# A change to a kernel

A Trainium2 kernel in raw Bass. Each change is traced through the code before it is run; then its result is given, and at the end why.

## The inputs

From the reference program:

~~~python
kernel_name = 'mk_flamingo_gated_d1_seqx_r4_4a05f3'
~~~

The reference program's inputs, by name, type and shape:

~~~text
x: float32 [16, 100, 256]
ctx_1024: float32 [16, 361, 256]
g_xattn: float32 [1]
g_ffn: float32 [1]
L0_xattn_Wq: float32 [256, 256]
L0_xattn_bq: float32 [256]
L0_xattn_Wk: float32 [256, 256]
L0_xattn_bk: float32 [256]
L0_xattn_Wv: float32 [256, 256]
L0_xattn_bv: float32 [256]
L0_xattn_Wh: float32 [256, 256]
L0_xattn_bh: float32 [256]
L0_ffn_norm_w: float32 [256]
L0_ffn_w1: float32 [1024, 256]
L0_ffn_w3: float32 [1024, 256]
L0_ffn_w2: float32 [256, 1024]
L0_ffn_gate_w: float32 [8, 256]
L0_ffn_a1: float32 [8, 16, 256]
L0_ffn_b1: float32 [8, 1024, 16]
L0_ffn_a3: float32 [8, 16, 256]
L0_ffn_b3: float32 [8, 1024, 16]
L0_ffn_a2: float32 [8, 16, 1024]
L0_ffn_b2: float32 [8, 256, 16]
~~~

## The kernel

This version passes the check below. Parts that the changes do not touch are left out, as marked.

~~~python
from contextlib import ExitStack
import concourse.bass as bass
from concourse import mybir
ALU = mybir.AluOpType
ACT = mybir.ActivationFunctionType
F32 = mybir.dt.float32
F32R = mybir.dt.float32r
U32 = mybir.dt.uint32
I32 = mybir.dt.int32
AX = mybir.AxisListType
B, S, D = 16, 100, 256
T, TP = 361, 362
H, DH = 16, 16
KT = D // 128
NQ = 4
T0 = [0, 121, 241]
TW = [121, 120, 120]
NT = len(T0)
UN = NQ * NT
VW = DH + 1
CS = 4 * S
# ... lines 22 to 28 left out
def program(nc, x, ctxT, g_x, g_f, wqT, bq, wkT, bk, wvT, bv, whT, bh,
            norm_w, w1T, w3T, w2T, agT, b1T, b3T, a2T, b2T, out):
    es = ExitStack()
    with es:
        sb = lambda n, s, d=F32: es.enter_context(nc.sbuf_tensor(n, s, d))
        sem = lambda n: es.enter_context(nc.semaphore(n))
        o_dram = nc.dram_tensor("o_dram", [B, H * S, DH], F32, kind="Internal").ap()
        v_dram = nc.dram_tensor("v_dram", [H * S, DH], F32, kind="Internal").ap()
        q_dram = nc.dram_tensor("q_dram", [2, 128, NC, 4 * KT * S], F32, kind="Internal").ap()
        xs = sb("xs", [S, B, D])
        ident = sb("ident", [128, 128])
# ... lines 40 to 78 left out
        sba = lambda n, s, d=F32: mid.enter_context(nc.sbuf_tensor(n, s, d))
        wst = sba("wst", [128, 2, KT, D])
        wkv = sba("wkv", [128, 2, 2, KT, D], F32R)
        craw = sba("craw", [128, 2, KT, TP])
        cth = sba("cth", [128, 2, 2, KT, TP], F32R)
        KS, QS = [None] * 3, [None] * 3
        KS[1] = sba("KS1", [97, 4, KT, TP], F32R)
        QS[1] = sba("QS1", [97, 4, 2, KT, S], F32R)
        kn = sba("kn", [128, 2, 2, KT, TP], F32R)
        for n in (2, 0):
            KS[n] = sba(f"KS{n}", [97, 4, KT, TP], F32R)
            QS[n] = sba(f"QS{n}", [97, 4, 2, KT, S], F32R)
        va = sba("va", [121, 3, NT, H, VW])
        pt = sba("pt", [121, UN, CS])
        wh = sba("wh", [128, KT, D])
        bqs = sba("bqs", [128, KT])
        bks = sba("bks", [128, KT])
# ... lines 96 to 102 stand in the diff
        xr = sba("xr", [S, D])
        ot = sba("ot", [128, KT, S])
        mid.close()
        w1h, w3h, b1h, b3h, a2h = [sb(n + "h", sh, F32R) for n, sh in shapes[0:5]]
        w2h = sb("w2h", [128, FT, D], F32R)
        agh = sb("agh", [128, KT, E_ + 2 * ER], F32R)
        tth, ttl, uth, utl, mk, wbT = [[None] * 2 for _ in range(6)]
        tth[0] = sb("tth0", [128, KT, CS], F32R)
        ttl[0] = sb("ttl0", [128, KT, CS], F32R)
# ... lines 112 to 127 left out
        with ExitStack() as half:
            zt = half.enter_context(nc.sbuf_tensor("zt", [ER, 2, CS], F32))
# ... lines 130 to 132 left out
        wbT[1] = sb("wbT1", [128, 2, CS])
        uth[1] = sb("uth1", [ER, 4, CS], F32R)
        utl[1] = sb("utl1", [ER, 4, CS], F32R)
        ps = [es.enter_context(nc.psum_tensor(f"bank{i}", [128, 512], F32)) for i in range(8)]
        pS, pT, pO, pP = ps[0:2], ps[2:5], ps[5], ps[6:8]
        pY, pU, pZ = ps[0:2], ps[2:4], ps[4:6]
        later = NC - 1
        bG = [ps[6]] + [ps[6]] * later
        bU = [(ps[1], ps[0])] + [(ps[7], ps[6])] * later
# ... lines 142 to 148 stand in the diff
        lo_f, hi_f = slice(0, FT // 2), slice(FT // 2, FT)
        pieces = [(ag[:], agh[:], agl[:])]
        for cs, fs in ((lo_half, lo_f), (hi_half, hi_f)):
# ... lines 152 to 158 stand in the diff
                 "pe_u a_uh d_ul pe_ix d_mk p_md pe_w a_wb d_u0 p_u1 pe_h1 pe_h3 a_sil d_hb d_aw a_awh p_awl d_aws a_sh p_sl "
                 "pe_z d_zt d_zm pe_fy pe_b2 a_fo d_fo pe_out f_out").split()
        m = {n: sem("s_" + n) for n in names}
        QD = 6 * 16
        kst = [[sem(f"s_kst{i}_{g}") for g in range(4)] for i in range(3)]
        klst = [[sem(f"s_klst{i}_{g}") for g in range(4)] for i in range(3)]
        q_first = sem("s_q_first")
        x_half = sem("s_x_half")
        ones_in = sem("s_ones_in")
# ... lines 168 to 172 left out
        ctx_sw = [sem(f"s_ctx_sw{i}") for i in range(2)]
# ... lines 174 to 176 left out
        def wait(eng, name, value):
            s = m[name] if isinstance(name, str) else name
            if isinstance(value, int) and value <= 0:
                return
            eng.wait_ge(s, value)
        STEPS = range(-2, B + 2)
        has_k = lambda i: 0 <= i + 2 < B
        has_s = lambda i: 0 <= i + 1 < B
        has_c = lambda i: 0 <= i + 3 < B
        has_u = lambda i: 0 <= i < B
        has_o = lambda i: 0 <= i - 1 < B
        has_y = lambda i: 0 <= i - 1 <= B
        @block.sync
        def _(sp):
# ... lines 191 to 193 left out
            sp.dma_start(wq[:], wqT).then_inc(m["wq_in"], 16)
            sp.dma_start(bqs[:], bq).then_inc(m["wq_in"], 16)
# ... lines 196 to 199 left out
            sp.wait_ge(m["ones"], 1)
# ... lines 201 to 207 left out
            def body(i):
                if i == -2:
# ... lines 210 to 214 left out
                    sp.wait_ge(m["zero"], 3)
                    sp.wait_ge(q_first, 32)
                    src = q_dram[0].rearrange("(g o p) c s -> o p g c s", g=4, o=2)
                    for row in (0, 64):
                        for odd in range(2):
                            sp.dma_start(QS[0][row + DH * odd:row + DH * odd + DH, :, odd, :, :].rearrange("p g j s -> p g (j s)").bitcast(F32),
# ... lines 221 to 226 left out
                if i == -1:
# ... lines 228 to 235 left out
                    sp.dma_start(v_dram.rearrange("(h s) d -> h s d", h=H), spread(bv.rearrange("(h o d) -> h o d", h=H, o=1), 1, S)).then_inc(m["w_in"], 16)
                    sp.dma_start(wh[:], whT).then_inc(m["w_in"], 16)
                if has_o(i):
                    wait(sp, "dve_on", i)
                    sp.dma_start(o_dram[i - 1].rearrange("(h s) d -> s h d", h=H), on[:]).then_inc(m["xo"], 16)
                if has_k(i) and i >= 0:
                    wait(sp, "pe_st", i * UN)
                    sp.wait_ge(m["pe_s"], i * H + H)
                    sp.wait_ge(m["act_kh"], KT * (i + 3))
                    k_stack(i + 2, 0)
                if has_k(i) and i >= 0:
                    for g in range(1, 4):
                        k_stack(i + 2, g)
                if i == 0:
                    sp.wait_ge(m["w_in"], 2 * 16)
                    sp.dma_start(xr[:], v_dram.rearrange("(r c) d -> r (c d)", c=H)).then_inc(m["xi"], 16)
                if has_o(i):
                    wait(sp, "xo", 16 * i)
                    wait(sp, "pe_onT", i)
                    sp.dma_start(xr[:], o_dram[i - 1].rearrange("(r c) d -> r (c d)", c=H)).then_inc(m["xi"], 16)
# ... lines 256 to 262 left out
        def _(pool):
            nc.gpsimd.memset(ident[:], 0.0).then_inc(m["ident_ok"], 1)
            pool.wait_ge(m["ident_ok"], 1)
            nc.gpsimd.affine_select(out=ident[:], in_=ident[:], compare_op=ALU.not_equal, fill=1.0, base=0,
                                    pattern=[[-1, 128]], channel_multiplier=1).then_inc(m["ident_ok"], 1)
            nc.gpsimd.iota(erow_i[:], pattern=[[0, 1]], base=0, channel_multiplier=1).then_inc(m["iota_ok"], 1)
            for n in range(3):
                nc.gpsimd.memset(QS[n][:].bitcast(F32), 0.0).then_inc(m["zero"], 1)
# ... lines 271 to 273 left out
            def ctx_low(b):
                if b == 1:
                    pool.wait_ge(m["ctx_ha"], 1)
                else:
                    pool.wait_ge(m["ctx_h"], b if b else 1)
                nc.gpsimd.tensor_tensor(cth[:, b % 2, 1], craw[:, b % 2], cth[:, b % 2, 0].bitcast(F32), ALU.subtract).then_inc(m["ctx_l"], 1)
            def q_load(b, row, hl):
                src = q_dram[hl].rearrange("(g o p) c s -> o p g c s", g=4, o=2)[:, :, :, b // 4, b % 4 * KT * S:(b % 4 + 1) * KT * S]
                for odd in range(2):
                    pool.dma_start(QS[b % 3][row + DH * odd:row + DH * odd + DH, :, odd, :, :].rearrange("p g j s -> p g (j s)").bitcast(F32),
                                   src[odd]).then_inc(qst[b % 3], 16)
            def ctx_load(b):
                wait(pool, "ctx_l", b - 1)
                pool.dma_start(craw[:, b % 2, :, 0:T], ctxT[b]).then_inc(ctx_sw[b % 2], 16)
# ... lines 288 to 303 left out
            pool.wait_ge(m["zero"], 3)
            pool.wait_ge(q_first, 32)
            src = q_dram[1].rearrange("(g o p) c s -> o p g c s", g=4, o=2)
            for odd in range(2):
                pool.dma_start(QS[0][32 + DH * odd:32 + DH * odd + DH, :, odd, :, :].rearrange("p g j s -> p g (j s)").bitcast(F32),
# ... lines 309 to 312 left out
            def body(i):
# ... lines 314 to 317 left out
                if i >= -1 and has_k(i):
                    wait(pool, "pe_st", i * UN)
# ... lines 320 to 323 left out
                if 2 <= i < B:
                    pool.wait_ge(m["xn_ok"], B - 2)
                    pool.wait_ge(m["tbh_ok"], 1)
                    for b in range(i - 2, B if i == B - 1 else i - 1):
                        nc.gpsimd.tensor_tensor(xs[:, b, :], xs[:, b, :], tbh[:], ALU.add).then_inc(m["xb_ok"], 1)
                if i >= 0 and has_k(i):
                    wait(pool, "pe_st", i * UN)
                    wait(pool, "pe_s", i * H + H)
                    k_stack_low(i + 2)
                if i >= -1 and has_c(i):
# ... lines 334 to 336 left out
                if i == -1:
                    pool.dma_start(bhs[:], spread(bh.rearrange("(o d) -> o d", o=1), 0, S)).then_inc(m["sm_in"], 16)
                    pool.dma_start(gx[:], spread(g_x.rearrange("(o d) -> o d", o=1), 0, 128)).then_inc(m["sm_in"], 16)
                    pool.dma_start(gf[:], spread(g_f.rearrange("(o d) -> o d", o=1), 0, 128)).then_inc(m["sm_in"], 16)
                    pool.dma_start(nw[:], norm_w).then_inc(m["sm_in"], 16)
# ... lines 342 to 393 left out
        def _(act):
            act.dma_start(xs[:, 2:4, :], x[2:4].rearrange("b s d -> s b d")).then_inc(x_half, 16)
            act.dma_start(wst[:, 0], wkT).then_inc(m["wk_in"], 16)
            act.dma_start(craw[:, 0, :, 0:T], ctxT[0]).then_inc(ctx_in[0], 16)
            act.dma_start(bks[:], bk).then_inc(m["wk_in"], 16)
            act.dma_start(wst[:, 1], wvT).then_inc(m["wv_in"], 16)
            act.dma_start(craw[:, 1, :, 0:T], ctxT[1]).then_inc(ctx_in[1], 16)
            def high_w(w):
                wait(act, ("wk_in", "wv_in")[w], (32, 16)[w])
                nc.scalar.activation(wkv[:, w, 0], wst[:, w], ACT.Copy).then_inc(m["wkv_h"], 1)
            def ctx_high():
# ... lines 405 to 410 stand in the diff
                                     (pT[2], pO)[n % 2][:, 0:2 * KT * S].rearrange("p (b k s) -> p b k s", b=2, k=KT),
                                     ACT.Copy).then_inc(m["xnT_ok"], 1)
            def q_high(c, j):
                act.wait_ge(m["q_mm"], c * KT + j + 1)
                wait(act, q_out[c % 2], 32 * (c // 2))
                if c == 2:
                    act.wait_ge(q_first, 32)
                nc.scalar.activation(qn[:, c % 2, 0, :, j, :], pT[j][:, 0:CS].rearrange("p (b s) -> p b s", b=4), ACT.Identity, bias=bqs[:, j:j + 1]).then_inc(m["q_h"], 1)
            def q_store(c):
# ... lines 420 to 422 left out
            def k_high(b, j):
                act.wait_ge(m["pe_k"], KT * b + j + 1)
                if j == 0 and b > 1:
                    for g in range(4):
                        wait(act, kst[(b - 2) % 3][g], stacked(32, b - 2, (b - 2) % 3))
                nc.scalar.activation(kn[:, b % 2, 0, j, :], pP[(1, 0)[j]][:, 0:TP], ACT.Identity,
                                     bias=bks[:, j:j + 1]).then_inc(m["act_kh"], 1)
            def v_out(b, t):
                bank = (pS[0], pS[1], pT[2])[t] if b == 0 else pP[1] if b == 1 and t == 1 else pP[0]
                act.wait_ge(m["pe_v"], NT * b + t + 1)
# ... lines 433 to 449 stand in the diff
                act.wait_ge(m["pe_st"], n + 1)
                wait(act, "pe_pv", n - UN + 1)
                nc.scalar.activation(pt[0:TW[t], u, :], pT[u % 3][0:TW[t], 0:CS], ACT.Exp,
                                     scale=float(DH) ** -0.5).then_inc(m["act_e"], 1)
            def normed(c):
                act.wait_ge(m["xnT_t"], 2 * c - 2)
                act.wait_ge(m["nmr_ok"], 3)
                act.wait_ge(m["xn_ok"], 6)
                for b in range(4 * c, 4 * c + 4):
                    nc.scalar.activation(xn[:, b % 8, :], xs[:, b, :], ACT.Identity, bias=nmr[:, b:b + 1],
                                         scale=rstd[:, b:b + 1]).then_inc(m["xn_ok"], 1)
            def rooted(n, b0, b1):
                act.wait_ge(m["st3"], n + 1)
                nc.scalar.activation(rstd[:, b0:b1], rv[:, b0:b1], ACT.Sqrt).then_inc(m["rstd_ok"], 1)
            rooted(0, 0, 4)
            act.wait_ge(m["nmr_ok"], 1)
            for b in range(2, 4):
                nc.scalar.activation(xn[:, b, :], xs[:, b, :], ACT.Identity, bias=nmr[:, b:b + 1], scale=rstd[:, b:b + 1]).then_inc(m["xn1_ok"], 1)
# ... lines 468 to 471 left out
            act.wait_ge(m["wq_in"], 32)
# ... lines 473 to 477 left out
            act.wait_ge(m["va_ok"], 1)
# ... lines 479 to 483 left out
            ctx_high()
            q_high(1, 0)
            q_high(1, 1)
            rooted(2, 8, B)
            k_high(1, 0)
            k_high(1, 1)
            normed(2)
            turned(4)
            turned(5)
# ... lines 493 to 498 stand in the diff
            turned(6)
            turned(7)
            nc.scalar.activation(warm_e[:], nmr[:, 0:1], ACT.Exp).then_inc(m["exp_ok"], 1)
            q_high(3, 0)
            q_high(3, 1)
            v_out(1, 2)
            def w_high(p):
                whole_w, high, low = pieces[p]
                if p == 0:
                    act.wait_ge(m["fw_in"], 11 * 16)
                    act.wait_ge(m["pe_v"], NT * B)
                    act.wait_ge(m["pe_st"], (B - 2) * UN)
                nc.scalar.activation(high, whole_w, ACT.Copy).then_inc(m["a_w"], 1)
# ... lines 512 to 516 left out
            def tokens_high(n, j):
                act.wait_ge(m["pe_t1"], 2 * n + j + 1)
                if n == 0:
                    act.wait_ge(m["pe_st"], (B - 2) * UN)
                bank = pX[n][j]
                nc.scalar.activation(tth[n % 2][:, j], bank[:, 0:CS], ACT.Copy, scale=nw[:, j:j + 1]).then_inc(m["a_tth"], 1)
# ... lines 523 to 525 left out
            def u_high(n, a):
                act.wait_ge(m["pe_u"], 2 * n + a + 1)
                nc.scalar.activation(uTh[:, a], bU[n][a][:, 0:CS], ACT.Copy).then_inc(m["a_uh"], 1)
            def weight_rows(n):
                act.wait_ge(m["pe_w"], n + 1)
                for slot in range(2):
                    nc.scalar.activation(wbT[n % 2][:, slot], bW[n][slot][:, 0:CS], ACT.Copy).then_inc(m["a_wb"], 1)
# ... lines 533 to 537 left out
            def slot_high(g, slot):
                act.wait_ge(m["d_aw"], 2 * g + slot + 1)
                wait(act, "pe_z", g - 1)
                nc.scalar.activation(awh[:, g % 2, slot], hb[:, slot], ACT.Copy).then_inc(m["a_awh"], 1)
            def sum_high(g):
                act.wait_ge(m["d_aws"], g + 1)
                wait(act, "pe_fy", g - 1)
                nc.scalar.activation(awsh[:, g % 2], aws[:], ACT.Copy).then_inc(m["a_sh"], 1)
            def out_half(c):
                act.wait_ge(m["pe_b2"], 2 * c + 1)
                nc.scalar.activation(fo[:, 0], pY[0][:, 0:CS], ACT.Copy).then_inc(m["a_fo"], 1)
            def body(i):
                b = i + 2
                if has_o(i):
# ... lines 552 to 558 stand in the diff
                expo(i, 1)
                if has_k(i):
                    k_high(b, 1)
                expo(i, 2)
                if i == B - 2:
                    w_high(0)
                expo(i, 3)
                expo(i, 4)
                expo(i, 5)
                if has_k(i):
                    wait(act, "pe_pv", i * UN)
                    v_out(b, 0)
# ... lines 571 to 591 stand in the diff
                    nc.scalar.activation(tgx[:], gx[:], ACT.Tanh).then_inc(m["tg_ok"], 1)
                    nc.scalar.activation(tgf[:], gf[:], ACT.Tanh).then_inc(m["tgf_ok"], 1)
                if i == 1:
                    q_store(3)
                if i == B - 3:
                    for k in range(4):
                        normed_x(0, k)
                if i == B - 2:
# ... lines 600 to 606 stand in the diff
                act.wait_ge(m["pe_pv"], i * UN)
                act.wait_ge(m["pe_oT"], i - 1)
                nc.scalar.activation(osb[:].rearrange("p q s -> p (q s)"), pO[:, 0:CS], ACT.Copy).then_inc(m["act_o"], 1)
                w_high(4)
                expo(i, 3)
                expo(i, 4)
                expo(i, 5)
                u_high(0, 0)
                u_high(0, 1)
                expo(i, 6)
                expo(i, 7)
                expo(i, 8)
                halves_of_weight(0)
                w_high(5)
                expo(i, 9)
# ... lines 622 to 627 left out
            act.wait_ge(m["pe_pv"], B * UN)
            act.wait_ge(m["pe_oT"], B - 1)
            nc.scalar.activation(osb[:].rearrange("p q s -> p (q s)"), pO[:, 0:CS], ACT.Copy).then_inc(m["act_o"], 1)
# ... lines 631 to 659 left out
        def _(dve):
            nc.vector.memset(va[:, :, :, :, DH:VW], 1.0).then_inc(m["va_ok"], 1)
            nc.vector.memset(craw[:, :, :, T:TP], 0.0).then_inc(m["craw_ok"], 1)
            nc.vector.memset(KS[0][96:97].bitcast(F32), 1.0).then_inc(m["ones"], 1)
            def ctx_high(b):
                if b == 0:
                    dve.wait_ge(ctx_in[0], 16)
                else:
                    dve.wait_ge(ctx_sw[b % 2], 16 * (b // 2))
                    dve.wait_ge(m["pe_v"], NT * (b - 1))
                nc.vector.tensor_copy(cth[:, b % 2, 0], craw[:, b % 2]).then_inc(m["ctx_h"], 1)
            def stat(c):
                dve.wait_ge(x_in[c], 16)
                for b in range(4 * c, 4 * c + 4):
                    if b == 2:
                        dve.wait_ge(x_half, 16)
                    nc.vector.bn_stats(stats[:, b, :], xs[:, b, :]).then_inc(m["st0"], 1)
            def spread_of(n, b0, b1):
                dve.wait_ge(m["st0"], b1)
                for b in range(b0, b1):
                    nc.vector.bn_aggr(mv[:, b, :], stats[:, b, :]).then_inc(m["st1"], 1)
                dve.wait_ge(m["st1"], b1)
                nc.vector.tensor_scalar(rv[:, b0:b1], mv[:, b0:b1, 1], LN_EPS, None, ALU.add).then_inc(m["st2"], 1)
                dve.wait_ge(m["st2"], n + 1)
                nc.vector.reciprocal(rv[:, b0:b1], rv[:, b0:b1]).then_inc(m["st3"], 1)
            def shift_of(n, b0, b1):
                dve.wait_ge(m["rstd_ok"], n + 1)
                nc.vector.scalar_tensor_tensor(nmr[:, b0:b1], mv[:, b0:b1, 0], -1.0, rstd[:, b0:b1], ALU.mult, ALU.mult).then_inc(m["nmr_ok"], 1)
                dve.wait_ge(m["nmr_ok"], n + 1)
            def normed(b0, b1):
                for b in range(b0, b1):
                    nc.vector.tensor_scalar(xn[:, b % 8, :], xs[:, b, :], rstd[:, b:b + 1], nmr[:, b:b + 1],
                                            ALU.mult, ALU.add).then_inc(m["xn_ok"], 1)
# ... lines 693 to 697 left out
            def k_low(b, j):
# ... lines 699 to 702 left out
                nc.vector.scalar_tensor_tensor(kn[:, b % 2, 1, j, :], pP[(1, 0)[j]][:, 0:TP], bks[:, j:j + 1],
# ... lines 704 to 750 left out
            def weights_of_two(n):
                dve.wait_ge(m["a_th"], n + 1)
                for slot, half in ((0, 0.5), (1, -0.5)):
                    nc.vector.tensor_scalar(pk[:, 2 + slot], th[:], half, 0.5, ALU.mult, ALU.add).then_inc(m["d_wk"], 1)
# ... lines 755 to 796 left out
            def added(c, pair):
                dve.wait_ge(m["pe_out"], 2 * c + pair + 1)
                xb = xs[:, 4 * c + 2 * pair:4 * c + 2 * pair + 2, :].rearrange("p b d -> p (b d)")
                nc.vector.scalar_tensor_tensor(xb, ps[6 + pair][0:S, 0:2 * D], tgf[0:S, :], xb, ALU.mult, ALU.add).then_inc(m["f_out"], 1)
            def shares(i):
                dve.wait_ge(m["pe_oT"], i)
                o3 = pP[1][0:S, :].rearrange("p (h c) -> p h c", c=32)
                nc.vector.reciprocal(rz[:].rearrange("p (h o) -> p h o", o=1), o3[:, :, DH:VW]).then_inc(m["dve_rz"], 1)
            def quotient(i):
                o3 = pP[1][0:S, :].rearrange("p (h c) -> p h c", c=32)
                dve.wait_ge(m["dve_rz"], i)
                wait(dve, "xo", 16 * (i - 1))
                nc.vector.tensor_tensor(on[:], o3[:, :, 0:DH], spread(rz[:].rearrange("p (h o) -> p h o", o=1), 2, DH),
                                        ALU.mult).then_inc(m["dve_on"], 1)
            def turned_o(i):
                dve.wait_ge(m["pe_onT"], i)
                nc.vector.tensor_copy(ot[:].rearrange("p k s -> p (k s)"), pP[1][:, 0:KT * S]).then_inc(m["dve_ot"], 1)
            def first_sum(i):
                dve.wait_ge(m["pe_y"], i)
                wait(dve, "xb_ok", i - 1)
                nc.vector.scalar_tensor_tensor(xs[:, i - 2, :], pP[1][0:S, 0:D], tgx[0:S, :], xs[:, i - 2, :],
                                               ALU.mult, ALU.add).then_inc(m["dve_x1"], 1)
# ... lines 819 to 826 stand in the diff
            nc.vector.tensor_scalar(erow_s[:], erow_i[:], 4, None, ALU.logical_shift_right).then_inc(m["erow_s"], 1)
            dve.wait_ge(m["erow_s"], 1)
            nc.vector.tensor_copy(erow[:], erow_s[:]).then_inc(m["erow_ok"], 1)
            dve.wait_ge(m["erow_ok"], 1)
            stat(0)
            spread_of(0, 0, 4)
            shift_of(0, 0, 4)
            normed(0, 2)
            ctx_high(0)
            stat(1)
            dve.wait_ge(m["wq_in"], 32)
# ... lines 838 to 851 left out
            head(0, 0)
            head(0, 1)
            spread_of(2, 8, B)
            head(0, 2)
            head(0, 3)
            shift_of(2, 8, B)
            k_low(1, 0)
            head(0, 4)
            head(0, 5)
            k_low(1, 1)
            head(0, 6)
            head(0, 7)
            q_low(2, 0)
            head(0, 8)
            q_low(2, 1)
            head(0, 9)
            ctx_high(2)
            head(0, 10)
            head(0, 11)
            head(0, 12)
            q_low(3, 0)
            head(0, 13)
            q_low(3, 1)
            head(0, 14)
            head(0, 15)
            def body(i):
                b = i + 2
                head(i + 1, 0)
# ... lines 880 to 894 stand in the diff
                head(i + 1, 8)
                if i == B - 2:
                    tokens_low(0, 0)
                head(i + 1, 9)
                head(i + 1, 10)
                head(i + 1, 11)
                if has_y(i):
                    turned_o(i)
                head(i + 1, 12)
# ... lines 904 to 911 stand in the diff
                    dve.wait_ge(m["pe_y"], 1)
                    dve.wait_ge(m["tg_ok"], 1)
                    nc.vector.tensor_tensor(bhs[:], pP[1][0:S, 0:D], bhs[:], ALU.add).then_inc(m["bh_ok"], 1)
                    dve.wait_ge(m["bh_ok"], 1)
                    nc.vector.tensor_scalar(tbh[:], bhs[:], tgx[0:S, :], None, ALU.mult).then_inc(m["tbh_ok"], 1)
                elif has_y(i):
                    first_sum(i)
                if 0 <= i - 3 < 11:
# ... lines 920 to 998 left out
        def _(pe):
            mm = nc.tensor.matmul
            pe.wait_ge(m["ident_ok"], 2)
            def turn(n):
                if n == 1:
                    pe.wait_ge(m["xn1_ok"], 2)
                else:
                    pe.wait_ge(m["xn_ok"], 2 * n + 2 if n == 0 else 2 * n)
                if n == 2:
                    pe.wait_ge(m["act_v"], 3)
                wait(pe, "xnT_ok", n - 1)
                for k in range(2):
                    for j in range(KT):
                        last = nc.tensor.transpose((pT[2], pO)[n % 2][:, (k * KT + j) * S:(k * KT + j + 1) * S],
                                                   xn[:, (2 * n + k) % 8, j * 128:(j + 1) * 128], ident[0:S, 0:S])
                last.then_inc(m["xnT_t"], 1)
            def q_proj(c, j):
                if j == 0:
                    pe.wait_ge(m["wq_in"], 32)
                    pe.wait_ge(m["xnT_ok"], 2 * c + 2)
# ... lines 1019 to 1029 left out
            def k_part(b, j, p0, p1):
                for p in range(p0, p1):
                    (hw, hc), k = TERMS[p // KT], p % KT
                    last = mm(pP[(1, 0)[j]][:, 0:TP], wkv[:, 0, hw, k, j * 128:(j + 1) * 128],
                              cth[:, b % 2, hc, k, :], start=p == 0, stop=p == 5)
                if p1 == 6:
                    last.then_inc(m["pe_k"], 1)
            def v_proj(b, t):
                v_part(b, t, 0, 6)
            def v_part(b, t, p0, p1):
                bank = (pS[0], pS[1], pT[2])[t] if b == 0 else pP[1] if b == 1 and t == 1 else pP[0]
                for p in range(p0, p1):
                    (hw, hc), k = TERMS[p // KT], p % KT
                    last = mm(bank[0:TW[t], 0:D], cth[:, b % 2, hc, k, T0[t]:T0[t] + TW[t]],
                              wkv[:, 1, hw, k, :], start=p == 0, stop=p == 5)
                if p1 == 6:
                    last.then_inc(m["pe_v"], 1)
            def s_head(b, h):
                n = b * H + h
                g, j = h // 4, h % 4 // 2
                if h == 0:
                    if b == 0:
                        pe.wait_ge(qs0, 64)
                    wait(pe, qst[b % 3], stacked(QD, b, b % 3) - (64 if b % 3 == 0 else 0))
                if h % 4 == 0:
                    wait(pe, kst[b % 3][g], stacked(32, b, b % 3))
                    wait(pe, klst[b % 3][g], stacked(16, b, b % 3))
                if b == 0 and h < 2:
                    pe.wait_ge(m["act_v"], h + 1)
# ... lines 1059 to 1075 stand in the diff
                              KS[b % 3][:, q, j, T0[t]:T0[t] + TW[t]],
                              QS[b % 3][:, q, :, j, :], start=True, stop=True)
                last.then_inc(m["pe_st"], 1)
            def pv_unit(b, u):
                n = b * UN + u
# ... lines 1081 to 1086 stand in the diff
                    last = mm(pO[32 * g:32 * g + VW, q * S:(q + 1) * S], va[0:TW[t], b % 3, t, 4 * q + g, :],
                              pt[0:TW[t], u, g * S:(g + 1) * S], start=t == 0, stop=t == NT - 1)
                last.then_inc(m["pe_pv"], 1)
            def o_turn(i):
# ... lines 1091 to 1097 stand in the diff
                    last = nc.tensor.transpose(pP[1][0:S, q * 128:(q + 1) * 128], osb[:, q, :], ident[:])
# ... lines 1099 to 1105 stand in the diff
                    wait(pe, "dve_x1", i - 2)
                wait(pe, "xi", 16 * i)
                for j in range(KT):
                    last = nc.tensor.transpose(pP[1][:, j * S:(j + 1) * S],
                                               xr[:, j * 128:(j + 1) * 128], ident[0:S, 0:S])
                last.then_inc(m["pe_onT"], 1)
            def y_proj(i):
                wait(pe, "dve_ot", i)
                if i == 1:
                    pe.wait_ge(m["w_in"], 2 * 16)
                for k in range(KT):
                    last = mm(pP[1][0:S, 0:D], ot[:, k, :], wh[:, k, :], start=k == 0, stop=k == KT - 1)
                last.then_inc(m["pe_y"], 1)
            tt, ut, agw = (tth, ttl), (uth, utl), (agh, agl)
            def token_turn(n, j):
# ... lines 1121 to 1127 stand in the diff
                    pe.wait_ge(m["dve_x1"], B)
                else:
                    pe.wait_ge(m["f_out"], 2 * (n - 1))
                pe.wait_ge(m["a_tx"], 4 * n + 4)
                for k in range(4):
                    last = nc.tensor.transpose(bank[:, k * S:(k + 1) * S], tx[:, k, j * 128:(j + 1) * 128], ident[0:S, 0:S])
                last.then_inc(m["pe_t1"], 1)
            def gate(n):
                if n == 0:
                    pe.wait_ge(m["p_w"], 1)
                    pe.wait_ge(m["dve_s"], H * B)
                pe.wait_ge(m["d_ttl"], 2 * n + 2)
                for k in range(4):
                    for t, (hw, hc) in enumerate(TERMS):
                        for j in range(KT):
                            last = mm(bG[n][0:S, k * E_:(k + 1) * E_], tt[hc][n % 2][:, j, k * S:(k + 1) * S],
                                      agw[hw][:, j, 0:E_], start=t + j == 0, stop=t + j == 3)
                last.then_inc(m["pe_g"], 1)
            def u_proj(n):
                for a in range(2):
# ... lines 1148 to 1154 stand in the diff
                                      tt[hc][n % 2][:, j, :], start=t + j == 0, stop=t + j == 3)
                    last.then_inc(m["pe_u"], 1)
            def index_turn(n):
                pe.wait_ge(m["d_ul"], 2 * n + 2)
                pe.wait_ge(m["d_ix"], n + 1)
                for slot in range(2):
                    for k in range(4):
                        last = nc.tensor.transpose(bI[n][slot][:, k * S:(k + 1) * S], spread(pk[:, slot, k:k + 1], 1, 128), ident[0:S, 0:S])
                last.then_inc(m["pe_ix"], 1)
            def weight_turn(n):
                pe.wait_ge(m["d_mk"], 2 * n + 2)
                pe.wait_ge(m["d_wk"], 2 * n + 2)
                for slot in range(2):
                    for k in range(4):
                        last = nc.tensor.transpose(bW[n][slot][:, k * S:(k + 1) * S], spread(pk[:, 2 + slot, k:k + 1], 1, 128), ident[0:S, 0:S])
                last.then_inc(m["pe_w"], 1)
            def up(g, a):
                c, f = g // FT, g % FT
                fs = slice(f * 128, (f + 1) * 128)
                if g == 0:
                    pe.wait_ge(m["act_e"], B * UN)
# ... lines 1176 to 1202 left out
            def low(g):
                c, f = g // FT, g % FT
                if g == 0:
                    pe.wait_ge(m["act_o"], B)
# ... lines 1207 to 1219 left out
            def down(g, half):
                c, f = g // FT, g % FT
                ds = slice(half * 128, (half + 1) * 128)
                if f == 0 and c:
                    pe.wait_ge(m[("a_fo", "d_fo")[half]], c)
                if half == 0:
# ... lines 1226 to 1232 left out
                for t, (hw, hc) in enumerate(TERMS):
                    last = mm(pY[half][:, 0:CS], (w2h, w2l)[hw][:, f, ds], (awsh, awsl)[hc][:, g % 2], start=f + t == 0, stop=False)
                if half:
                    last.then_inc(m["pe_fy"], 1)
            def down_low(c):
                pe.wait_ge(m["d_zm"], c + 1)
                for half in range(2):
                    mm(pY[half][:, 0:CS], b2s[:, half * 128:(half + 1) * 128], zm[:], start=False, stop=True).then_inc(m["pe_b2"], 1)
            def out_turn(c):
# ... lines 1242 to 1244 left out
                for k in range(4):
                    for half in range(2):
                        col = k % 2 * D + half * 128
                        last = nc.tensor.transpose(ps[6 + k // 2][0:S, col:col + 128], fo[:, half, k * S:(k + 1) * S], ident[:])
                    if k % 2:
                        last.then_inc(m["pe_out"], 1)
            for _ in range(34):
                nc.tensor.transpose(pP[0][:, 0:128], ident[:], ident[:])
# ... lines 1253 to 1266 left out
            s_head(0, 0)
            s_head(0, 1)
            pe.wait_ge(m["dve_kl"], 1)
            k_proj(1, 0)
            s_head(0, 2)
            s_head(0, 3)
            pe.wait_ge(m["dve_kl"], 2)
            k_proj(1, 1)
            s_head(0, 4)
            s_head(0, 5)
            s_head(0, 6)
            turn(4)
            turn(5)
            s_head(0, 7)
            q_proj(2, 0)
            s_head(0, 8)
            pe.wait_ge(m["dve_kl"], 3)
# ... lines 1284 to 1294 stand in the diff
            turn(7)
            q_proj(3, 0)
            s_head(0, 13)
            q_proj(3, 1)
            s_head(0, 14)
            pe.wait_ge(m["act_v"], 4)
            v_proj(1, 2)
            s_head(0, 15)
            pe.wait_ge(ones_in, 32)
            pe.wait_ge(m["xnT_ok"], 2 * NC)
            pe.wait_ge(m["q_l"], KT * NC + KT)
            def body(i):
# ... lines 1307 to 1390 stand in the diff
                gate(0)
                st_unit(i, 3)
                st_unit(i, 4)
                st_unit(i, 5)
                pv_unit(i, 0)
                pv_unit(i, 1)
                pv_unit(i, 2)
                o_turn(i)
                u_proj(0)
                st_unit(i, 6)
                st_unit(i, 7)
                st_unit(i, 8)
                pv_unit(i, 3)
# ... lines 1404 to 1406 left out
                st_unit(i, 9)
                st_unit(i, 10)
                st_unit(i, 11)
# ... lines 1410 to 1412 left out
                on_turn(i)
# ... lines 1414 to 1421 left out
            for g in range(NC * FT):
# ... lines 1423 to 1442 left out
                if g < 2:
                    on_turn(B + g)
# ... lines 1445 to 1497 left out
~~~

## The check

Each version is built for the chip and then run in the instruction-level simulator with its race detector on. The run must end, and the outputs must be finite and agree with the reference within bounds. A version can fail by a data race, a semaphore race, a deadlock, NaN or inf, wrong values, a read of memory that it has not written, or a refusal by the build. The simulator fills memory that was never written with NaN and refuses most reads of bytes that still belong to an earlier tile. The race detector takes semaphore waits and drains, with what follows from them, as order. Queue order serves between TensorE's matmuls and transposes, except in the row-tile case below; on another engine it does not order a compute instruction's write after an earlier compute instruction's read, whatever the distance. It also counts as data races, when nothing orders them, two engines on one PSUM bank and 32-partition quadrant, reads included; two matmuls from different row tiles of one tiling mode into one bank and quadrant; and two Pool instructions in which different Q7 cores both read or both write the same 16 partitions, the cores being counted from each operand's start partition. A wait on an engine's compute instruction covers its earlier compute instructions. Most reads of SBUF or PSUM bytes last written under another tensor's name are refused, padding included.

## Change 1, to the kernel above

~~~diff
--- before.py
+++ after.py
@@ -96,7 +96,6 @@
         bhs = sba("bhs", [S, D])
         tbh = sba("tbh", [S, D])
         nmax = sba("nmax", [S, H])
-        crow = sba("crow", [H // 2, 2, S], F32R)
         osb = sba("osb", [128, NQ, S])
         rz = sba("rz", [S, H])
         on = sba("on", [S, H, DH])
@@ -142,7 +141,7 @@
         bI = [(ps[6], ps[1])] + [(ps[6], ps[7])] * later
         bW = [(ps[0], ps[6])] + [(ps[6], ps[7])] * later
         pX = [(ps[6], ps[6])] + [ps[6:8]] * later
-        row_bank = lambda b, half: ps[0] if (b, half) == (B - 1, 1) else pP[(1, 0)[half]]
+        row_bank = lambda b, g: ps[0] if (b, g) == (B - 1, 2) else (pP[1] if b == 0 else pO, pP[1], pP[0], pO)[g]
         TERMS = ((0, 0), (1, 0), (0, 1))
         up_w, up_b = ((w1h, w1l), (w3h, w3l)), ((b1h, b1l), (b3h, b3l))
         lo_half, hi_half = slice(0, F // 2), slice(F // 2, F)
@@ -152,7 +151,7 @@
             pieces += [(w1[:, :, cs], w1h[:, :, cs], w1l[:, :, cs]), (w3[:, :, cs], w3h[:, :, cs], w3l[:, :, cs]),
                        (b1s[:, cs], b1h[:, cs], b1l[:, cs]), (b3s[:, cs], b3h[:, cs], b3l[:, cs]),
                        (a2[:, fs], a2h[:, fs], a2l[:, fs]), (w2[:, fs], w2h[:, fs], w2l[:, fs])]
-        names = ("wq_in wk_in wv_in w_in sm_in cr_a cr_b exp_ok xo xi zero craw_ok ident_ok st0 st1 st2 st3 rstd_ok nmr_ok xb_ok xn_ok xn1_ok xnT_t xnT_ok ones va_ok "
+        names = ("wq_in wk_in wv_in w_in sm_in exp_ok xo xi zero craw_ok ident_ok st0 st1 st2 st3 rstd_ok nmr_ok xb_ok xn_ok xn1_ok xnT_t xnT_ok ones va_ok "
                  "q_mm q_h q_l tg_ok bh_ok tbh_ok wkv_h wkv_l ctx_ha ctx_h ctx_l pe_k act_kh dve_kl pe_v act_v "
                  "pe_cT act_c pe_s dve_s pe_st act_e pe_pv act_o pe_oT dve_rz dve_on pe_onT dve_ot pe_y dve_x1 done "
                  "fw_in iota_ok erow_s erow_ok tgf_ok g0 g1 nw a_w p_w a_tx pe_t1 a_tth d_ttl pe_g d_lg d_max d_idx d_dm d_ix a_th d_wk "
@@ -405,6 +404,10 @@
                 act.wait_ge(ctx_in[1], 16)
                 act.wait_ge(m["craw_ok"], 1)
                 nc.scalar.activation(cth[:, 1, 0], craw[:, 1], ACT.Copy).then_inc(m["ctx_ha"], 1)
+            def ctx_high_of(b):
+                act.wait_ge(ctx_sw[b % 2], 16 * (b // 2))
+                act.wait_ge(m["pe_v"], NT * (b - 1))
+                nc.scalar.activation(cth[:, b % 2, 0], craw[:, b % 2], ACT.Copy).then_inc(m["ctx_h"], 1)
             def turned(n):
                 act.wait_ge(m["xnT_t"], n + 1)
                 nc.scalar.activation(xnT[:, :, 2 * n * S:2 * (n + 1) * S].rearrange("p k (b s) -> p b k s", b=2),
@@ -433,17 +436,10 @@
                 nc.scalar.activation(va[0:TW[t], b % 3, t, :, 0:DH],
                                      bank[0:TW[t], 0:D].rearrange("p (h d) -> p h d", h=H),
                                      ACT.Copy).then_inc(m["act_v"], 1)
-            def row_out(b, half):
-                row_copy(b, half)
-                row_send(b, half)
-            def row_copy(b, half):
-                act.wait_ge(m["pe_cT"], 2 * b + half + 1)
-                wait(act, ("cr_a", "cr_b")[half], 16 * b)
-                nc.scalar.activation(crow[:, half, :], row_bank(b, half)[0:H // 2, 0:S], ACT.Copy).then_inc(m["act_c"], 1)
-            def row_send(b, half):
-                act.wait_ge(m["act_c"], 2 * b + half + 1)
-                act.dma_start(QS[b % 3][96:97, 2 * half:2 * half + 2, :, :, :].rearrange("o a b c d -> o (a b c d)").bitcast(F32),
-                              crow[:, half, :].bitcast(F32)).then_inc(m[("cr_a", "cr_b")[half]], 16)
+            def row_out(b, g):
+                act.wait_ge(m["pe_cT"], 4 * b + g + 1)
+                nc.scalar.activation(QS[b % 3][96:97, g, :, :, :].rearrange("o b c d -> o (b c d)"), row_bank(b, g)[0:1, 0:CS],
+                                     ACT.Copy).then_inc(m["act_c"], 1)
             def expo(b, u):
                 n = b * UN + u
                 t = u % NT
@@ -493,6 +489,7 @@
             q_high(2, 0)
             row_out(0, 0)
             q_high(2, 1)
+            row_out(0, 1)
             v_out(1, 0)
             normed(3)
             v_out(1, 1)
@@ -552,7 +549,8 @@
                     wait(act, "pe_pv", i * UN)
                     wait(act, "pe_oT", i - 1)
                     nc.scalar.activation(osb[:].rearrange("p q s -> p (q s)"), pO[:, 0:CS], ACT.Copy).then_inc(m["act_o"], 1)
-                row_out(i, 1)
+                row_out(i, 2)
+                row_out(i, 3)
                 expo(i, 0)
                 if has_k(i):
                     k_high(b, 0)
@@ -571,21 +569,23 @@
                 if i == B - 2:
                     tokens_high(0, 0)
                 expo(i, 6)
-                row_copy(i + 1, 0)
+                row_out(i + 1, 0)
                 expo(i, 7)
+                row_out(i + 1, 1)
                 if has_k(i):
                     v_out(b, 1)
                 if i == B - 2:
                     w_high(1)
                 expo(i, 8)
                 expo(i, 9)
-                row_send(i + 1, 0)
                 if i == B - 2:
                     tokens_high(0, 1)
                 expo(i, 10)
                 expo(i, 11)
                 if has_k(i):
                     v_out(b, 2)
+                if has_c(i):
+                    ctx_high_of(i + 3)
                 if i == 0:
                     q_store(2)
                     act.wait_ge(m["sm_in"], 4 * 16)
@@ -600,7 +600,8 @@
                     w_high(2)
                     w_high(3)
             def last_step(i):
-                row_out(i, 1)
+                row_out(i, 2)
+                row_out(i, 3)
                 expo(i, 0)
                 expo(i, 1)
                 expo(i, 2)
@@ -819,8 +820,8 @@
             def head(b, h):
                 n = b * H + h
                 dve.wait_ge(m["pe_s"], n + 1)
-                if h % 8 == 0:
-                    wait(dve, "pe_cT", 2 * b - 1 + h // 8)
+                if h % 4 == 0:
+                    wait(dve, "pe_cT", 4 * b - 3 + h // 4)
                 pos = h // 4 * 4 + h % 2 * 2 + h % 4 // 2
                 nc.vector.tensor_reduce(nmax[:, pos:pos + 1], pS[h % 2][0:S, 0:T], AX.X, ALU.max, negate=True).then_inc(m["dve_s"], 1)
             dve.wait_ge(m["iota_ok"], 1)
@@ -880,15 +881,15 @@
                 head(i + 1, 1)
                 head(i + 1, 2)
                 head(i + 1, 3)
+                head(i + 1, 4)
                 if has_k(i):
                     k_low(b, 0)
-                head(i + 1, 4)
                 head(i + 1, 5)
                 if has_k(i):
                     k_low(b, 1)
+                head(i + 1, 6)
                 if has_o(i):
                     shares(i)
-                head(i + 1, 6)
                 head(i + 1, 7)
                 if has_o(i):
                     quotient(i)
@@ -904,8 +905,6 @@
                 if i == B - 2:
                     tokens_low(0, 1)
                 head(i + 1, 13)
-                if has_c(i):
-                    ctx_high(i + 3)
                 head(i + 1, 14)
                 head(i + 1, 15)
                 if i == 1:
@@ -1059,17 +1058,20 @@
                 wait(pe, "dve_s", n - 1)
                 mm(pS[h % 2][0:S, 0:TP], QS[b % 3][0:96, g, h % 2, j, :], KS[b % 3][0:96, g, j, :],
                    start=True, stop=True).then_inc(m["pe_s"], 1)
-            def row_turn(b, half):
-                wait(pe, "dve_s", H * b + 8 * half + 8)
-                nc.tensor.transpose(row_bank(b, half)[0:H // 2, 0:S], nmax[:, 8 * half:8 * half + 8],
-                                    ident[0:S, 0:S]).then_inc(m["pe_cT"], 1)
+            def row_turn(b, g):
+                wait(pe, "dve_s", H * b + 4 * g + 4)
+                if row_bank(b, g) is pO:
+                    wait(pe, "act_o", b if g == 3 else b - 1)
+                    if b and g == 0:
+                        pe.wait_ge(m["act_c"], 4 * b)
+                for k in range(4):
+                    last = nc.tensor.transpose(row_bank(b, g)[0:1, k * S:(k + 1) * S], nmax[:, 4 * g + k:4 * g + k + 1], ident[0:S, 0:S])
+                last.then_inc(m["pe_cT"], 1)
             def st_unit(b, u):
                 n = b * UN + u
                 q, t = u // NT, u % NT
-                if u == 0:
-                    wait(pe, "cr_a", 16 * (b + 1))
-                if u == UN // 2:
-                    wait(pe, "cr_b", 16 * (b + 1))
+                if t == 0:
+                    pe.wait_ge(m["act_c"], 4 * b + q + 1)
                 wait(pe, "act_e", n - 2)
                 for j in range(KT):
                     last = mm(pT[u % 3][0:TW[t], j * 2 * S:(j + 1) * 2 * S],
@@ -1081,6 +1083,7 @@
                 q, t = u // NT, u % NT
                 if u == 0:
                     wait(pe, "act_o", b)
+                    pe.wait_ge(m["act_c"], min(4 * b + 5, 4 * B))
                     pe.wait_ge(m["act_v"], NT * (b + 1))
                 pe.wait_ge(m["act_e"], n + 1)
                 for g in range(4):
@@ -1091,7 +1094,7 @@
                 if has_k(i):
                     wait(pe, "dve_kl", KT * (i + 2) + 1)
                 else:
-                    wait(pe, "act_c", min(2 * i + 1, 2 * B))
+                    wait(pe, "act_c", min(4 * i + 2, 4 * B))
                     wait(pe, "dve_x1", i - 2)
                 wait(pe, "act_o", i)
                 for q in range(NQ):
@@ -1099,7 +1102,7 @@
                 last.then_inc(m["pe_oT"], 1)
             def on_turn(i):
                 if has_s(i):
-                    wait(pe, "act_c", 2 * i + 3)
+                    pe.wait_ge(m["act_c"], 4 * i + 6)
                 elif has_o(i):
                     wait(pe, "dve_on", i)
                 else:
@@ -1121,7 +1124,7 @@
                 bank = pX[n][j]
                 if n == 0:
                     if j == 0:
-                        pe.wait_ge(m["act_c"], 2 * (B - 1))
+                        pe.wait_ge(m["act_c"], 4 * (B - 1))
                     else:
                         pe.wait_ge(m["d_ttl"], 1)
                 elif n == 1:
@@ -1148,7 +1151,7 @@
                     if a and n:
                         pe.wait_ge(m["d_lg"], n + 1)
                     elif a:
-                        pe.wait_ge(m["act_c"], 2 * B)
+                        pe.wait_ge(m["act_c"], 4 * B)
                     for t, (hw, hc) in enumerate(TERMS):
                         for j in range(KT):
                             last = mm(bU[n][a][:, 0:CS], agw[hw][:, j, E_ + a * ER:E_ + (a + 1) * ER],
@@ -1284,11 +1287,13 @@
             row_turn(0, 0)
             q_proj(2, 1)
             s_head(0, 9)
+            pe.wait_ge(m["act_c"], 1)
+            row_turn(0, 1)
             pe.wait_ge(m["dve_kl"], 4)
             v_proj(1, 0)
             s_head(0, 10)
             s_head(0, 11)
-            pe.wait_ge(m["act_c"], 1)
+            pe.wait_ge(m["act_c"], 2)
             v_proj(1, 1)
             s_head(0, 12)
             turn(6)
@@ -1307,84 +1312,89 @@
                 b = i + 2
                 s_head(i + 1, 0)
                 wait(pe, "act_v", min(NT * (i + 2), NT * B))
-                wait(pe, "act_c", 2 * i)
-                row_turn(i, 1)
-                st_unit(i, 0)
+                wait(pe, "act_c", 4 * i)
+                row_turn(i, 2)
                 s_head(i + 1, 1)
                 if has_k(i):
                     if i == 2:
                         pe.wait_ge(m["tbh_ok"], 1)
-                    pe.wait_ge(m["act_c"], 2 * i + 1)
+                    pe.wait_ge(m["act_c"], 4 * i + 2)
                     wait(pe, "dve_x1", i - 2)
                     pe.wait_ge(m["ctx_h"], b)
                     k_part(b, 0, 0, 3)
+                row_turn(i, 3)
                 s_head(i + 1, 2)
                 if has_k(i):
                     pe.wait_ge(m["ctx_l"], b + 1)
                     k_part(b, 0, 3, 6)
                 s_head(i + 1, 3)
-                if has_k(i):
-                    pe.wait_ge(m["act_c"], 2 * i + 2)
+                st_unit(i, 0)
+                st_unit(i, 1)
+                s_head(i + 1, 4)
+                if has_k(i):
+                    pe.wait_ge(m["act_c"], 4 * i + 3)
                     k_part(b, 1, 0, 3)
-                s_head(i + 1, 4)
-                st_unit(i, 1)
                 if has_k(i):
                     k_part(b, 1, 3, 6)
                 s_head(i + 1, 5)
                 st_unit(i, 2)
+                st_unit(i, 3)
+                s_head(i + 1, 6)
                 if has_o(i):
                     o_turn(i)
-                st_unit(i, 3)
                 st_unit(i, 4)
-                s_head(i + 1, 6)
+                s_head(i + 1, 7)
                 if i == B - 2:
                     token_turn(0, 0)
-                s_head(i + 1, 7)
                 st_unit(i, 5)
                 if has_k(i):
                     pe.wait_ge(m["dve_kl"], KT * b + 2)
                     v_part(b, 0, 0, 3)
+                st_unit(i, 6)
+                if has_k(i):
                     v_part(b, 0, 3, 6)
-                st_unit(i, 6)
                 s_head(i + 1, 8)
                 st_unit(i, 7)
+                row_turn(i + 1, 0)
                 s_head(i + 1, 9)
                 st_unit(i, 8)
                 if has_o(i):
                     pe.wait_ge(m["dve_on"], i)
                 else:
                     pe.wait_ge(m["dve_kl"], KT * b + 1)
-                row_turn(i + 1, 0)
+                row_turn(i + 1, 1)
                 if has_k(i):
                     pe.wait_ge(m["act_v"], NT * b + 1)
                     v_part(b, 1, 0, 3)
                 s_head(i + 1, 10)
                 if has_k(i):
                     v_part(b, 1, 3, 6)
-                if has_y(i):
-                    on_turn(i)
                 s_head(i + 1, 11)
                 if i == B - 2:
                     token_turn(0, 1)
                 st_unit(i, 9)
+                if has_y(i):
+                    on_turn(i)
                 st_unit(i, 10)
                 s_head(i + 1, 12)
+                st_unit(i, 11)
                 if has_k(i):
                     pe.wait_ge(m["act_v"], NT * b + 2)
                     v_part(b, 2, 0, 3)
-                    v_part(b, 2, 3, 6)
                 s_head(i + 1, 13)
-                st_unit(i, 11)
                 if has_y(i):
                     y_proj(i)
                 s_head(i + 1, 14)
+                if has_k(i):
+                    v_part(b, 2, 3, 6)
                 s_head(i + 1, 15)
                 for u in range(UN):
                     pv_unit(i, u)
             def last_step(i):
                 pe.wait_ge(m["act_v"], NT * B)
-                pe.wait_ge(m["act_c"], 2 * i)
-                row_turn(i, 1)
+                pe.wait_ge(m["act_c"], 4 * i)
+                row_turn(i, 2)
+                row_turn(i, 3)
                 st_unit(i, 0)
                 st_unit(i, 1)
                 st_unit(i, 2)
~~~

### Trace

1. Hunks in order.
   - The `crow` buffer goes, with semaphores `cr_a` and `cr_b`.
   - `row_bank` becomes per group: g 0 on pP[1] for b = 0 and otherwise pO, g 1 on pP[1], g 2 on pP[0], g 3 on pO. The pair (B-1, 2) uses ps[0].
   - ACT gains `ctx_high_of`. `row_out(b, g)` now writes QS row 96 directly from PSUM, with four `act_c` increments per batch.
   - The ACT preamble, `body` and `last_step` call it per group.
   - DVE `head` waits on `pe_cT` per 4 heads. `k_low` and `shares` shift, and `ctx_high(i + 3)` leaves DVE.
   - PE `row_turn` makes four [100,1] transposes per group. `st_unit`, `pv_unit`, `o_turn`, `on_turn`, `token_turn` and `u_proj` get new `act_c` values.
   - The PE preamble, `body` and `last_step` are reordered.

2. Layout of the row. `pos = h // 4 * 4 + h % 2 * 2 + h % 4 // 2` puts head (g, odd, j) at 4g + 2·odd + j. Transpose k writes columns k*100 to k*100+99 of partition 0. `QS[...][96:97, g]` flattened as (odd, j, s) holds 2·2·100 = 400 elements in the same order, and CS = 400. 400 fp32 take 1600 bytes, inside one 2 KiB bank. ScalarE may read PSUM and write SBUF. The output is F32R. The layout closes.

3. Is row 96 of QS free when ACT writes it? The last reader is `st_unit(b-3, 11)`, which PE issues before `row_turn(b, g)`, and ACT waits for `pe_cT >= 4b+g+1`. Pool's zero memset precedes the Q loads, `s_head` waits for those loads, and its result reaches ACT through `dve_s` and `pe_cT`. `s_head` reads only rows 0:96. `st_unit` waits for `act_c >= 4b+q+1`, exactly the group it reads. Closed.

4. Reuse of `nmax`. `head(b, 4g)` waits for `4b-3+g`, which is `row_turn(b-1, g)`. For b = 1, g = 2 that is 3, raised by `row_turn(0, 2)` early in PE `body(0)`. Closed.

5. `ctx_h` now has increments from two engines. Can a wait of 2 be met by the wrong one? DVE gives 1 and 2 in `ctx_high(0)` and `ctx_high(2)`. ACT's first is `ctx_high_of(3)` in `body(0)`, after `row_out(0, 2)`, whose `pe_cT` follows `dve_s >= 12`. DVE issues `ctx_high(2)` before `head(0, 10)`, so it is covered. For b = 3 the write to cth[:,1,0] waits for `pe_v >= 6`, past batch 1. The ordering closes.

6. Preamble banks. `row_turn(0, 0)` uses ps[7], then PE waits for `act_c >= 1` before `row_turn(0, 1)` on ps[7], and for 2 before `v_proj(1, 1)` there. ACT runs `row_out(0, 0)`, `q_high(2, 1)`, `row_out(0, 1)`, `v_out(1, 0)`. Their producers are `row_turn(0, 0)`, `q_proj(2, 1)`, `row_turn(0, 1)`, `v_proj(1, 0)`, in the same order. No cycle.

7. Middle trip, i = 5. `row_turn(5, 2)` uses ps[6] after `act_v >= 21`. `k_part(7, 0)` uses ps[7] after `act_c >= 22`, the group 1 copy. `row_turn(5, 3)` uses pO and waits for `act_o >= 5`. On ACT the `has_o` block makes increment number i before `row_out(i, 2)`, so the fifth comes in `body(5)` and the wait is met. `k_part(7, 1)` waits for 23, `row_out(5, 2)`. `row_turn(6, 0)` on pO waits for `act_c >= 24`, and `pv_unit(5, 0)` waits for 25, so both row copies have left pO.

8. Middle trip, DVE. `shares(5)` sits after `head(6, 6)`; PE issues `s_head(6, 6)` before `o_turn(5)`, so it can proceed. `row_turn(6, 1)` waits for `dve_on >= 5` and for 104 heads, and `s_head(6, 7)` is already issued. `turned_o(5)` after `head(6, 11)` needs `on_turn(5)`, whose `act_c >= 26` comes from `row_out(6, 1)` after `expo(5, 7)`. That trip completes.

9. Last trip, first group. `row_turn(15, 2)` writes ps[0], but its wait is `dve_s >= 240+8+4 = 252`. `head(15, 14)` is index 254 and reads pS[0]; completion makes `dve_s` 255. `s_head(15, 15)` waited only for 254. The `pv_unit(14, u)` calls between wait on `act_o`, `act_c >= 61`, `act_v` and `act_e`; the printed ACT chain to `expo(14, 11)` waits for no later head. So this PE write and DVE read of one bank have no printed order. In time, twelve PV units separate them, so an actual overlap is unlikely, though a semaphore-based detector could report it.

10. Last trip, group 3. `row_bank(15, 3)` is pO, so PE executes `wait(pe, "act_o", b if g == 3 else b - 1)` with value 15. ACT's increments in `body(i)` require `has_o(i)`: i = 1 to 14 gives 14. The fifteenth is in `last_step`. Does it precede the row copy?

11. ACT `last_step(15)` runs in this order:
    - `row_out(i, 2)`, `row_out(i, 3)`, `expo(i, 0)`, `expo(i, 1)`, `expo(i, 2)`
    - then `act.wait_ge(m["pe_pv"], i * UN)`, the wait on `pe_oT`, and the osb copy with `.then_inc(m["act_o"], 1)`.

    The hunk covers old lines 600 to 606 and the printed copy follows directly, so nothing hidden lies between. The last copy, after `pe_pv >= B * UN`, makes 16, which agrees with `low`'s `wait_ge(m["act_o"], B)`. The count is therefore 14 on entry to `last_step`.

12. The cycle. `row_out(15, 3)` waits for `pe_cT >= 64`, raised only by `row_turn(15, 3)`. PE holds that transpose until `act_o >= 15`, raised only by the osb copy behind `row_out(15, 3)` on ACT. PE calls `row_turn(i, 3)` before any `st_unit` of that step, so nothing else can release either. The old code had no `act_o` wait in `row_turn` and put the last row into ps[0], so ACT could copy the row before pO. In `body` the copy comes first, in `last_step` it comes after; only the last batch hangs.

13. Remaining places. `token_turn(0, 0)` waits for 60, past `row_out(14, 2)` on ps[6]. `u_proj` waits for 64, which is never reached given step 12.

14. Weighing. The ps[0] ordering gap of step 9 is met slightly earlier in program order, but is only a possible overlap. The ACT and PE cycle at batch 15 holds on every schedule and prevents the run from ending. The forecast is a deadlock in the last step, with a reported race as the main alternative.

Verdict before the run: it deadlocks (chance of passing: 2 in 100).

### Result

The version failed with a data race.

~~~text
PsumBankConflict: PSUM bank conflict (core 0): PE WRITE(bank0) and the earlier DVE READ(bank0) both use PSUM bank 0, partitions 0-31, and nothing orders them: the earlier instruction is DVE instruction #444 and engine PE is only synchronized with DVE instructions through #443.
Prior Instruction I-3674 : DVE TensorReduce wait:S[s_pe_s]>=255 out=[dt.float32@nmax_set+13:[[16, 100], [1, 1]]] in=[dt.float32@bank0_set:[[512, 100], [1, 361]]] op=AluOpType.max axis=AxisListType.X negate=True  update:S[s_dve_s]++1
Current Instruction I-8043 :  PE Matmult wait:S[s_dve_s]>=252 out=[dt.float32@bank0_set:[[512, 1], [1, 100]]] in=[dt.float32@ident_set:[[128, 100], [1, 100]], dt.float32@nmax_set+8:[[16, 100], [1, 1]]] start_tensor_calc=True stop_tensor_calc=True is_transpose=True tile_size=(128, 32) tile_position=(0, 0) 
~~~

## Trying a fix

Step 9 found it: I-8043, `row_turn(15, 2)`, writes bank 0 after `dve_s >= 252`, while DVE #444, I-3674, is `head(15, 14)`, the 255th. That transpose needs the count 256. Step 12's `act_o` cycle stands behind it and needs ACT's `osb` copy moved first.

~~~diff
--- before.py
+++ after.py
@@ -601,4 +601,7 @@
                     w_high(3)
             def last_step(i):
+                act.wait_ge(m["pe_pv"], i * UN)
+                act.wait_ge(m["pe_oT"], i - 1)
+                nc.scalar.activation(osb[:].rearrange("p q s -> p (q s)"), pO[:, 0:CS], ACT.Copy).then_inc(m["act_o"], 1)
                 row_out(i, 2)
                 row_out(i, 3)
@@ -606,7 +609,4 @@
                 expo(i, 1)
                 expo(i, 2)
-                act.wait_ge(m["pe_pv"], i * UN)
-                act.wait_ge(m["pe_oT"], i - 1)
-                nc.scalar.activation(osb[:].rearrange("p q s -> p (q s)"), pO[:, 0:CS], ACT.Copy).then_inc(m["act_o"], 1)
                 w_high(4)
                 expo(i, 3)
@@ -1060,5 +1060,5 @@
                    start=True, stop=True).then_inc(m["pe_s"], 1)
             def row_turn(b, g):
-                wait(pe, "dve_s", H * b + 4 * g + 4)
+                wait(pe, "dve_s", H * B if row_bank(b, g) is ps[0] else H * b + 4 * g + 4)
                 if row_bank(b, g) is pO:
                     wait(pe, "act_o", b if g == 3 else b - 1)
~~~

The count 256 covers both last heads, whose scores PE issued earlier. On ACT the copy needs `pe_pv >= 180` and `pe_oT >= 14`, both raised in PE's `body(14)`, so `act_o` reaches 15 before PE needs it. `pv_unit(15, 0)` still waits for `act_c >= 64`, so the row leaves pO first. The main risk is the tail: left-out lines may reuse banks, or memory moved by the removal of `crow`, under orders that the run never reached. Chance of passing: 82 in 100.

The patched version passed the check.

The run confirms that the two edits together end the reported race and let the last step finish; it tested neither alone, and the patched version was not run on a chip. The patch cures the fault. "That transpose needs the count 256" is too strong: 255 covers `head(15, 14)`, and `head(15, 15)` reads `ps[1]`. The extra count gives up overlap of `row_turn(15, 2)` with that last head.

## Why change 1 failed

The deciding rule is in the check: two engines on one PSUM bank and quadrant need an order from waits or drains, reads included. Before the change the last row also went to `ps[0]`, but half 1 waited for `H * b + 8 * half + 8` = 256, so every score read had ended. The Trainium skill's page, titled "PSUM — Partial Sum Buffer", says simultaneous access raises `PSUM_COLLISION`; whether the two would meet on a chip is unclear and not run.

The trace in hindsight. Step 9 found the exact pair, then judged it by elapsed time: "an actual overlap is unlikely, though a semaphore-based detector could report it". The check takes semaphore waits and drains, with what follows from them, as order, so distance between a PE write and a DVE read counts for nothing. With no wait reaching 255, the report was certain.

Step 14 repeated the slip, calling the gap "only a possible overlap" and ranking the deadlock above it. `last_step` prints `row_turn(i, 2)` before `row_turn(i, 3)`, so the unordered write executes before PE can block on `act_o >= 15`.

The cycle of steps 10 to 12 still follows from the code. It was not run, because the race stopped the simulation first. The patched version does not have it: the `osb` copy now precedes `row_out(i, 3)`, as in `body`.

To carry over. When a split transfer gives its earlier part a smaller wait, recheck that wait against every access by another engine to the bank and quadrant it writes, not only against its own input. Rank a conflict between two engines that no wait or drain orders, directly or through others, as certain for this detector once both accesses execute, however many instructions lie between.
